# A change to a kernel

A Trainium2 kernel in Tile for eight cores. Each change is traced through the code before it is run; then its result is given, and at the end why.

## The inputs

From the reference program:

~~~python
kernel_name = 'mk_macaron_d2_jaxref_r8_7d0402'
~~~

The reference program's inputs, by name, type and shape, before any split over the cores:

~~~text
L0_attn_x: bfloat16 [8, 256, 128]
L0_attn_ln_scale: bfloat16 [128]
L0_attn_ln_bias: bfloat16 [128]
L0_attn_W_hidden: bfloat16 [128, 512]
L0_attn_b_hidden: bfloat16 [512]
L0_attn_W_qk: bfloat16 [128, 128]
L0_attn_b_qk: bfloat16 [128]
L0_attn_os_weight: bfloat16 [2, 128]
L0_attn_os_bias: bfloat16 [2, 128]
L0_attn_W_out: bfloat16 [256, 128]
L0_attn_b_out: bfloat16 [128]
L0_ffn_norm_scale: bfloat16 [128]
L0_ffn_w_router: bfloat16 [8, 128]
L0_ffn_w_up: bfloat16 [8, 512, 128]
L0_ffn_w_down: bfloat16 [8, 128, 256]
L1_attn_wq: bfloat16 [128, 64]
L1_attn_bq: bfloat16 [64]
L1_attn_wk: bfloat16 [128, 64]
L1_attn_bk: bfloat16 [64]
L1_attn_wv: bfloat16 [128, 128]
L1_attn_bv: bfloat16 [128]
L1_attn_wo: bfloat16 [128, 128]
L1_attn_bo: bfloat16 [128]
L1_ffn_norm_scale: bfloat16 [128]
L1_ffn_w_router: bfloat16 [8, 128]
L1_ffn_w_up: bfloat16 [8, 704, 128]
L1_ffn_w_down: bfloat16 [8, 128, 352]
~~~

## The kernel

This version passes the check below.

~~~python
import random
import concourse.bass as bass
from concourse import mybir
F32 = mybir.dt.float32
BF = mybir.dt.bfloat16
HF = mybir.dt.float16
ACT = mybir.ActivationFunctionType
ALU = mybir.AluOpType
ENG = mybir.EngineType
P = 128
E = 8
NA = 6
NB = E - NA
ALL = ("core_a", "core_b", "hbm")
class Tile:
    def __init__(self, pool, shape, dt, name, tag=None, bufs=None, real=None, psum=False):
        self.pool, self.shape, self.dt, self.name = pool, list(shape), dt, name
        self.tag, self.bufs, self.real, self.psum = tag, bufs, real, psum
        self.closed = None
        self.hist = []
        self.ops = []
    def __getitem__(self, idx):
        return View(self, [], self.shape, 0, self.shape[1])[idx]
class View:
    def __init__(self, tile, chain, shape, lo, hi):
        self.tile, self.chain, self.shape, self.lo, self.hi = tile, chain, list(shape), lo, hi
    def __getitem__(self, idx):
        it = idx if isinstance(idx, tuple) else (idx,)
        shape, lo, hi = [], self.lo, self.hi
        for d, n in enumerate(self.shape):
            i = it[d] if d < len(it) else slice(None)
            a, b = (i, i + 1) if isinstance(i, int) else i.indices(n)[:2]
            if not isinstance(i, int):
                shape.append(b - a)
            if d == 1 and not self.chain:
                lo, hi = a, b
        return View(self.tile, self.chain + [("get", idx, {})], shape, lo, hi)
    def rearrange(self, pat, **kw):
        lhs, rhs = (p.split() for p in pat.replace("(", " ( ").replace(")", " ) ").split("->"))
        def groups(tok):
            out, cur = [], None
            for x in tok:
                if x == "(":
                    cur = []
                elif x == ")":
                    out.append(cur)
                    cur = None
                elif cur is None:
                    out.append([x])
                else:
                    cur.append(x)
            return out
        size = dict(kw)
        for names, n in zip(groups(lhs), self.shape):
            known = 1
            for x in names:
                known *= size.get(x, 1)
            for x in names:
                if x not in size:
                    size[x] = n // known
        shape = []
        for names in groups(rhs):
            n = 1
            for x in names:
                n *= size[x]
            shape.append(n)
        return View(self.tile, self.chain + [("rearrange", pat, kw)], shape, self.lo, self.hi)
    def unsqueeze(self, d):
        shape = self.shape[:d] + [1] + self.shape[d:]
        return View(self.tile, self.chain + [("unsqueeze", d, {})], shape, self.lo, self.hi)
    def broadcast_to(self, shape):
        return View(self.tile, self.chain + [("broadcast_to", shape, {})], shape, self.lo, self.hi)
    def size(self):
        n = 1
        for x in self.shape[1:]:
            n *= x
        return n
    def ap(self):
        t = self.tile
        if t.real is None:
            kw = {} if t.tag is None else {"tag": t.tag}
            if t.bufs is not None:
                kw["bufs"] = t.bufs
            t.real = t.pool.tile(t.shape, t.dt, name=t.name, **kw)
        v = t.real
        for what, arg, kw in self.chain:
            v = v[arg] if what == "get" else getattr(v, what)(arg, **kw)
        return v if self.chain else v[:]
class Op:
    __slots__ = ("eng", "emit", "cost", "preds", "succs", "prio", "idx", "start", "end", "news", "tiles", "npred", "est", "est0", "bias", "preads", "key")
LAT = {
    ("PE", "ACT"): 197, ("PE", "DVE"): 196, ("PE", "PE"): 0, ("PE", "POOL"): 196,
    ("ACT", "PE"): 175, ("ACT", "DVE"): 150, ("ACT", "ACT"): 170, ("ACT", "POOL"): 150,
    ("DVE", "PE"): 172, ("DVE", "ACT"): 200, ("DVE", "DVE"): 125, ("DVE", "POOL"): 155,
    ("POOL", "PE"): 110, ("POOL", "DVE"): 75, ("POOL", "ACT"): 110, ("POOL", "POOL"): 98,
}
LOOK = 60
NOISE, SEED = 200, 124976
AHEAD = 4000
ENGINES = ("PE", "ACT", "DVE", "POOL")
FIFO_SLOTS = {"gu": 4, "p0": 1, "p1": 1, "px0": 1, "px1": 1, "s": 6, "h": 6}
class Recorder:
    def __init__(self, nc):
        self.nc = nc
        self.sync = nc.sync
        self.bias = 0
        self.after = None
        self.ops = []
        self.vector = Proxy(self, "DVE", nc.vector)
        self.scalar = Proxy(self, "ACT", nc.scalar)
        self.tensor = Proxy(self, "PE", nc.tensor)
        self.gpsimd = Proxy(self, "POOL", nc.gpsimd)
    def load(self, queue, out, src, ready):
        queue.dma_start(out=out.ap(), in_=src)
        op = Op()
        op.eng, op.emit, op.cost, op.est = "DMA", None, 0, ready
        self.add(op, [], [out])
    def add(self, op, reads, writes):
        op.idx, op.bias, op.est0 = len(self.ops), self.bias, op.est
        op.preads = [v.tile for v in reads if v.tile.psum]
        op.preds, op.succs, op.news = {}, [], []
        op.tiles = []
        for v, w in [(v, False) for v in reads] + [(v, True) for v in writes]:
            t = v.tile
            for lo, hi, p, pw in t.hist:
                if p is not op and lo < v.hi and v.lo < hi and (w or pw):
                    raw = pw and not w
                    op.preds[p] = max(op.preds.get(p, 0), 1 if raw else 0)
        for v, w in [(v, False) for v in reads] + [(v, True) for v in writes]:
            v.tile.hist.append((v.lo, v.hi, op, w))
            if not v.tile.ops or v.tile.ops[-1] is not op:
                v.tile.ops.append(op)
            op.tiles.append(v.tile)
        if self.after is not None:
            op.preds.setdefault(self.after, 0)
        self.ops.append(op)
        return op
    def special(self, eng, emit, cost, reads, writes):
        op = Op()
        op.eng, op.emit, op.cost, op.est = eng, emit, cost, 0
        return self.add(op, reads, writes)
    def schedule(self, look, ahead, noise, seed):
        ops = self.ops
        for op in ops:
            op.npred, op.succs, op.est = len(op.preds), [], op.est0
            op.start = op.end = None
            for t in op.tiles:
                t.readers = {}
            for p in op.preds:
                p.succs.append(op)
        def lat(p, q):
            if p.eng == q.eng and not q.preds.get(p):
                return 0
            return LAT.get((p.eng, q.eng), 0)
        for op in reversed(ops):
            op.prio = op.cost + max((s.prio + lat(op, s) for s in op.succs), default=0)
        rng = random.Random(seed)
        for op in ops:
            op.key = op.prio + ahead * op.bias + noise * rng.random()
        slots = {k: [] for k in FIFO_SLOTS}
        placed = set()
        queue = {k: [] for k in FIFO_SLOTS if k != "gu" and k not in "sh"}
        seen = set()
        for op in ops:
            for t in op.tiles:
                if t.tag in queue and id(t) not in seen:
                    seen.add(id(t))
                    queue[t.tag].append(t)
        free = {e: 0.0 for e in ENGINES}
        ready = {e: [] for e in ENGINES}
        order = []
        def release(op):
            for s in op.succs:
                s.npred -= 1
                if s.npred == 0:
                    enter(s)
        def enter(op):
            if op.eng == "DMA":
                op.start = op.end = max([op.est] + [p.end + op.cost for p in op.preds])
                release(op)
                return
            op.est = max([op.est] + [p.end + lat(p, op) for p in op.preds])
            ready[op.eng].append(op)
        for op in [op for op in ops if op.npred == 0]:
            enter(op)
        def earliest(op):
            t0 = max(op.est, free[op.eng])
            for t in op.preads:
                for e, o in t.readers.items():
                    if e != op.eng:
                        t0 = max(t0, o.end + LAT[e, op.eng])
            for t in op.tiles:
                if t.tag in slots and id(t) not in placed:
                    if t.tag in queue and queue[t.tag][0] is not t:
                        return None
                    held = slots[t.tag]
                    if len(held) >= FIFO_SLOTS[t.tag]:
                        old = held[-FIFO_SLOTS[t.tag]]
                        for o in old.ops:
                            if o.end is None:
                                return None
                            t0 = max(t0, o.end + lat(o, op))
            return t0
        left = sum(op.eng != "DMA" for op in ops)
        while left:
            best = None
            for e in ENGINES:
                cand = [(earliest(op), op) for op in ready[e]]
                cand = [c for c in cand if c[0] is not None]
                if not cand:
                    continue
                first = min(c[0] for c in cand)
                t0, op = max((c for c in cand if c[0] <= first + look), key=lambda c: c[1].key)
                if best is None or t0 < best[0]:
                    best = (t0, op)
            assert best is not None, "no operation can go"
            t0, op = best
            ready[op.eng].remove(op)
            op.start, op.end = t0, t0 + op.cost * (1.6 if op.eng == "PE" and t0 < 4500 else 1)
            free_before = free[op.eng]
            free[op.eng] = op.end
            for t in op.tiles:
                if t.tag in slots and id(t) not in placed:
                    placed.add(id(t))
                    slots[t.tag].append(t)
                    if t.tag in queue:
                        queue[t.tag].pop(0)
            for t in op.preads:
                t.readers[op.eng] = op
            if op.eng == "PE":
                gap = t0 - free_before
                if t0 > 5000 and gap > 200 and all(o.end is not None and o.end <= free_before for t in slots["gu"][-4:] for o in t.ops):
                    order.append(int((gap - 60) / 68))
            order.append(op)
            release(op)
            left -= 1
        return order
def cost_of(eng, method, out, reads, kw):
    n = out.size()
    aps = sum(isinstance(kw.get(k), View) for k in ("scalar", "scalar1", "scalar2", "scale", "bias"))
    wide = any(v.tile.dt == F32 for v in reads + [out])
    psum = any(v.tile.psum for v in reads)
    if eng == "PE":
        f32 = any(v.tile.dt == F32 and not v.tile.psum for v in reads)
        return max(n * 0.52 * (2 if f32 and method == "transpose" else 4 if f32 else 1), 14)
    if eng == "ACT":
        return 52 + n * 0.833 + 93 * aps + (42 if not psum else 0)
    if eng == "DVE":
        if method == "memset":
            return 10 + n
        if method == "reciprocal":
            return 62 + n * 6.35
        if method == "bn_stats":
            return 202
        fast = not psum and (not wide or method in ("tensor_copy", "tensor_scalar"))
        if method == "tensor_copy" and not wide:
            fast = True
        return 65 + n * 1.042 * (0.5 if fast else 1) + 61 * aps
    if method == "memset":
        return 135
    if method == "affine_select":
        return 123 + n * 0.89
    if method == "tensor_copy":
        return 171 + n * 0.74
    if kw.get("op") is not None and kw.get("op") == ALU.pow:
        return 505
    if n <= 8:
        return 150 + 80 * (aps > 0)
    return 130 + n * 2.25
class Proxy:
    def __init__(self, rec, eng, real):
        self.rec, self.eng, self.real = rec, eng, real
    def __getattr__(self, method):
        def call(*args, **kw):
            if args:
                kw = dict(kw, out=args[0])
                if method == "transpose":
                    kw["in_"], kw["identity"] = args[1], args[2]
            if method == "memset":
                kw["value"] = args[1]
            writes = [kw[k] for k in ("out", "accum_out") if isinstance(kw.get(k), View)]
            reads = [v for k, v in kw.items() if isinstance(v, View) and k not in ("out", "accum_out")]
            op = Op()
            op.eng, op.est = self.eng, 0
            op.cost = cost_of(self.eng, method, kw["out"], reads, kw)
            def emit():
                real = {k: v.ap() if isinstance(v, View) else v for k, v in kw.items()}
                fn = getattr(self.real, method)
                if method == "memset":
                    return fn(real["out"], real["value"])
                if method == "transpose":
                    return fn(real["out"], real["in_"], real["identity"])
                if method == "matmul":
                    return fn(real.pop("out"), **real)
                return fn(**real)
            op.emit = emit
            self.rec.add(op, reads, writes)
            if self.eng == "PE":
                t = kw["out"].tile
                if kw.get("start", True) and t.closed is not None:
                    op.preds.setdefault(t.closed, 0)
                if kw.get("stop", True):
                    t.closed = op
        return call
class Pool:
    def __init__(self, pool, psum=False, now=False):
        self.pool, self.psum, self.now = pool, psum, now
    def tile(self, shape, dt, name, tag=None, bufs=None):
        t = Tile(self.pool, shape, dt, name, tag, bufs, psum=self.psum)
        if self.now:
            t.real = self.pool.tile(shape, dt, name=name)
        return t
def input_shard_spec():
    return {
        "L0_attn_x": (ALL, None, None),
        "L1_ffn_w_up": (ALL, None, None),
        "L1_ffn_w_down": (ALL, None, None),
    }
def kernel(tc, ins, outs):
    nc0 = tc.nc
    nc = Recorder(nc0)
    out = outs[0]
    with (
        tc.sbuf_pool(name="const", bufs=1) as cp0,
        tc.sbuf_pool(name="stat", bufs=3) as sp0,
        tc.sbuf_pool(name="work", bufs=2) as wp0,
        tc.psum_pool(name="psum", bufs=1) as pp0,
    ):
        cp, sp, wp, pp = Pool(cp0, now=True), Pool(sp0), Pool(wp0), Pool(pp0, psum=True)
        def chain(t, shape, dt, name):
            return pp.tile(shape, dt, name=name, tag=f"p{t}", bufs=1)
        def wide(t, shape, dt, name):
            return pp.tile(shape, dt, name=name, tag=f"px{t}", bufs=1)
        def bulk(shape, dt, name):
            return pp.tile(shape, dt, name=name, tag="gu", bufs=4)
        row1 = lambda k: ins[k].rearrange("(a d) -> a d", a=1)
        junk = cp.tile([P, 1], F32, name="junk")
        nc.vector.memset(junk[:], 1.0)
        nc.scalar.activation(out=junk[:], in_=junk[:], func=ACT.Silu)
        def load(out, src, ready, q=nc0.sync):
            nc.load(q, out, src, ready)
        xb = cp.tile([P, 2, P], BF, name="xb")
        load(xb[:], ins["L0_attn_x"][0].rearrange("(t p) d -> p t d", p=P), 2350)
        rows = [cp.tile([9, P], BF, name=f"rows{l}") for l in range(2)]
        load(rows[0][0:8], ins["L0_ffn_w_router"][:, :], 2700, nc0.scalar)
        load(rows[0][8:9], row1("L0_ffn_norm_scale"), 3500, nc0.scalar)
        up0 = [cp.tile([P, 2, 2, 2, P], BF, name=f"up0_{j}") for j in range(4)]
        dn0 = [cp.tile([P, 2, 256], BF, name=f"dn0_{j}") for j in range(4)]
        for j in range(4):
            es = slice(2 * j, 2 * j + 2)
            load(
                up0[j][:].rearrange("p e k c d -> p (e k) (c d)"),
                ins["L0_ffn_w_up"][es].rearrange("e (k p c) d -> p (e k) (c d)", p=P, c=2),
                3440 + 1190 * j,
            )
            load(dn0[j][:], ins["L0_ffn_w_down"][es].rearrange("e d h -> d e h"), 3840 + 1190 * j)
        wh = cp.tile([P, 512], BF, name="wh")
        load(wh[:], ins["L0_attn_W_hidden"][:, :], 7810)
        wqk = cp.tile([P, P], BF, name="wqk")
        load(wqk[:], ins["L0_attn_W_qk"][:, :], 8000)
        rowb = cp.tile([7, P], BF, name="rowb")
        col = {}
        r = 0
        for key, ap, n in (
            ("lns", row1("L0_attn_ln_scale"), 1),
            ("lnb", row1("L0_attn_ln_bias"), 1),
            ("bqk", row1("L0_attn_b_qk"), 1),
            ("osw", ins["L0_attn_os_weight"][:, :], 2),
            ("osb", ins["L0_attn_os_bias"][:, :], 2),
        ):
            load(rowb[r : r + n, :], ap, 9000)
            col[key] = r
            r += n
        brow = cp.tile([1, 1024], BF, name="brow")
        load(brow[:, 0:512], row1("L0_attn_b_hidden"), 9330)
        up1 = cp.tile([88, 2, 4, P], BF, name="up1")
        load(
            up1[:].rearrange("p k c d -> p k (c d)"),
            ins["L1_ffn_w_up"][0].rearrange("(k p c) d -> p k (c d)", k=2, c=4),
            10250,
        )
        dn1 = cp.tile([P, 352], BF, name="dn1")
        load(dn1[:], ins["L1_ffn_w_down"][0], 10520)
        wout = cp.tile([P, 2, P], BF, name="wout")
        load(wout[:], ins["L0_attn_W_out"].rearrange("(c p) d -> p c d", p=P), 10880)
        load(brow[:, 512:640], row1("L0_attn_b_out"), 10880)
        load(rows[1][0:8], ins["L1_ffn_w_router"][:, :], 11250)
        load(rows[1][8:9], row1("L1_ffn_norm_scale"), 11620)
        wqkvb = cp.tile([P, 256], BF, name="wqkvb")
        wqkv = cp.tile([P, 256], HF, name="wqkv")
        load(wqkvb[:, 0:64], ins["L1_attn_wq"][:, :], 12090)
        load(wqkvb[:, 64:128], ins["L1_attn_wk"][:, :], 12460)
        load(wqkvb[:, 128:256], ins["L1_attn_wv"][:, :], 12930)
        wob = cp.tile([P, P], BF, name="wob")
        wo = cp.tile([P, P], HF, name="wo")
        load(wob[:], ins["L1_attn_wo"][:, :], 13310)
        load(brow[:, 640:704], row1("L1_attn_bq"), 13510)
        load(brow[:, 704:768], row1("L1_attn_bk"), 13890)
        load(brow[:, 768:896], row1("L1_attn_bv"), 14270)
        load(brow[:, 896:1024], row1("L1_attn_bo"), 14650)
        ones = cp.tile([P, P], F32, name="ones")
        nc.vector.memset(ones[:], 1.0)
        idf = cp.tile([P, P], F32, name="idf")
        nc.gpsimd.affine_select(out=idf[:], in_=ones[:], pattern=[[1, P]], compare_op=ALU.is_equal, fill=0.0, base=0, channel_multiplier=-1)
        idb = cp.tile([P, P], BF, name="idb")
        nc.vector.tensor_copy(out=idb[:], in_=idf[:])
        idh = cp.tile([P, P], HF, name="idh")
        nc.vector.tensor_copy(out=idh[:], in_=idf[:])
        mhalf = cp.tile([P, 1], F32, name="mhalf")
        nc.vector.memset(mhalf[:], -0.5)
        invd = cp.tile([P, P], F32, name="invd")
        nc.gpsimd.memset(invd[:], 1.0 / P)
        FF = (1.0 + 1e-6) ** -0.5
        FA = (1.0 + 1e-5) ** -0.5
        nsc = [cp.tile([P, 1], F32, name=f"nsc{l}") for l in range(2)]
        wc = [cp.tile([P, 8], F32, name=f"wc{l}") for l in range(2)]
        wrm = cp.tile([P, P], BF, name="wrm")
        nc.vector.memset(wrm[:], 1.0)
        def keep_warm(n, src=None):
            src = wrm[:] if src is None else src
            w = bulk([P, P], F32, "warm")
            for _ in range(n):
                nc.tensor.matmul(w[:], lhsT=src, rhs=src, start=True, stop=True)
        def router_consts(l):
            vp = bulk([P, 9], BF, "vp")
            nc.tensor.transpose(vp[:], rows[l][:, :], idb[0:9, 0:9])
            nc.vector.tensor_scalar(out=nsc[l][:], in0=vp[:, 8:9], scalar1=FF, scalar2=None, op0=ALU.mult)
            w = cp.tile([P, 8], F32, name=f"wsc{l}")
            nc.vector.tensor_scalar(out=w[:], in0=vp[:, 0:8], scalar1=nsc[l][:], scalar2=0.5 if l else 1.0, op0=ALU.mult, op1=ALU.mult)
            yield
            mp = bulk([P, 8], F32, "mp")
            nc.tensor.matmul(mp[:], lhsT=invd[:], rhs=w[:], start=True, stop=True)
            nc.vector.scalar_tensor_tensor(out=wc[l][:], in0=mp[:], scalar=-1.0, in1=w[:], op0=ALU.mult, op1=ALU.add)
        X = [None, None]
        upT0 = [cp.tile([P, 2, 2, P], HF, name=f"upT0_{e}") for e in range(E)]
        dnT0 = [cp.tile([P, 2, 2, P], HF, name=f"dnT0_{j}") for j in range(E // 2)]
        def prep_up(e, new):
            ps = new([P, 4, P], BF, "tps")
            for k in range(2):
                for c in range(2):
                    nc.tensor.transpose(ps[:, 2 * k + c], up0[e // 2][:, e % 2, k, c], idb[:])
            nc.vector.tensor_copy(out=upT0[e][:].rearrange("p a b c -> p (a b c)"), in_=ps[:].rearrange("p a b -> p (a b)"))
        def prep_dn(j, new):
            ps = new([P, 4, P], BF, "tpd")
            for i in range(2):
                dv = dn0[j][:, i].rearrange("d (p c) -> d c p", c=2)
                for c in range(2):
                    nc.tensor.transpose(ps[:, 2 * i + c], dv[:, c], idb[:])
            nc.scalar.copy(out=dnT0[j][:].rearrange("p a b c -> p (a b c)"), in_=ps[:].rearrange("p a b -> p (a b)"))
        gathered = cp.tile([P, 1], F32, name="gathered")
        mine1 = cp.tile([P, 9, P], HF, name="mine1")
        every1 = cp.tile([P, E, 9, P], HF, name="every1")
        def prep1():
            nc.gpsimd.memset(mine1[96:128, 8], 0.0)
            nc.gpsimd.memset(mine1[:, 2, 96:128], 0.0)
            nc.gpsimd.memset(mine1[:, 5, 96:128], 0.0)
            dp = cp.tile([P, 352], BF, name="dp")
            nc.gpsimd.tensor_copy(out=dp[:].rearrange("d (c p) -> d c p", c=4), in_=dn1[:].rearrange("d (p c) -> d c p", c=4))
            for k in range(2):
                ps = bulk([P, 4, 88], BF, "tps")
                for c in range(4):
                    nc.tensor.transpose(ps[:, c], up1[:, k, c], idb[0:88, 0:88])
                nc.vector.tensor_copy(
                    out=mine1[:, 3 * k : 3 * k + 3].rearrange("p a b -> p (a b)")[:, 0:352],
                    in_=ps[:].rearrange("p a b -> p (a b)"),
                )
            ps2 = bulk([P, 3, P], BF, "tps2")
            for c in range(3):
                n = P if c < 2 else 96
                nc.tensor.transpose(ps2[0:n, c], dp[:, c * P : c * P + n], idb[:])
            nc.scalar.copy(out=mine1[:, 6:8], in_=ps2[:, 0:2])
            nc.scalar.copy(out=mine1[0:96, 8], in_=ps2[0:96, 2])
            def gather():
                with tc.collective(replica_groups=[list(range(8))], shared_outs=[every1.real[:]], sems=1) as cc:
                    (recv,) = cc.sems
                    cc.remote_dma_broadcast_einops(
                        every1.real[:].rearrange("p r a b -> p r (a b)"),
                        mine1.real[:].rearrange("p a b -> p (a b)"),
                        remote_sem=recv, repeat="R p f -> S p R f",
                    )
                    cc.wait_inc(recv, 16, acquire=[every1.real[:]])
            nc.special("POOL", gather, 100, [mine1[:]], [gathered[:]])
            op = Op()
            op.eng, op.emit, op.cost, op.est = "DMA", None, 9000, 0
            nc.add(op, [gathered[:]], [every1[:]])
        def moments(t):
            st = sp.tile([P, 6], F32, name=f"st{t}")
            nc.vector.bn_stats(out=st[:], in_=X[t][:])
            mv = sp.tile([P, 2], F32, name=f"mv{t}")
            nc.vector.bn_aggr(out=mv[:], in_=st[:])
            return mv
        def rpow(t, mv, eps, name, k=1.0):
            a = sp.tile([P, 1], F32, name=f"{name}a{t}")
            if k == 1.0:
                nc.vector.tensor_scalar(out=a[:], in0=mv[:, 1:2], scalar1=eps, scalar2=None, op0=ALU.add)
            else:
                nc.vector.tensor_scalar(out=a[:], in0=mv[:, 1:2], scalar1=eps, scalar2=k, op0=ALU.add, op1=ALU.mult)
            o = sp.tile([P, 1], F32, name=f"{name}{t}")
            nc.gpsimd.tensor_tensor(out=o[:], in0=a[:], in1=mhalf[:], op=ALU.pow)
            return o
        class Ffn:
            pass
        def normalized(t, mv, r, dt, name):
            xn = wp.tile([P, P], dt, name=f"{name}{t}")
            nc.vector.tensor_scalar(out=xn[:], in0=X[t][:], scalar1=mv[:, 0:1], scalar2=r[:], op0=ALU.subtract, op1=ALU.mult)
            return xn
        dg_ins = {}
        def diag(t, c, e0, n, name):
            dg = wp.tile([P, n, P], HF, name=f"{name}{t}", bufs=2)
            nc.gpsimd.affine_select(
                out=dg[:], in_=c[:, e0 : e0 + n].unsqueeze(2).broadcast_to([P, n, P]),
                pattern=[[0, n], [1, P]], compare_op=ALU.is_equal, fill=0.0, base=0, channel_multiplier=-1,
            )
            return dg
        def ffn_pre(l, t, f):
            mv = moments(t)
            rq = rpow(t, mv, 1e-11 / (1 + 1e-6), "rq")
            f.cb = chain(t, [P, 4, P], F32, "cb")
            nc.tensor.transpose(f.cb[:, 3], X[t][:], idf[:])
            yield
            x32 = wp.tile([P, P], F32, name=f"x32{t}")
            nc.scalar.copy(out=x32[:], in_=f.cb[:, 3])
            yield
            xh = normalized(t, mv, rq, HF, "xh")
            yield
            nc.tensor.matmul(f.cb[:, 0], lhsT=xh[:], rhs=idh[:], start=True, stop=True)
            sc = f.cb[:, 1, 0:8]
            nc.tensor.matmul(sc, lhsT=x32[:], rhs=wc[l][:], start=True, stop=True)
            yield
            xT = wp.tile([P, P], HF, name=f"xT{t}")
            nc.scalar.activation(out=xT[:], in_=f.cb[:, 0], func=ACT.Identity, scale=nsc[l][:])
            f.xT = xT[:]
            mx = sp.tile([P, 8], F32, name=f"mx{t}")
            nc.vector.max(out=mx[:], in_=sc)
            ss = sp.tile([P, 8], F32, name=f"ss{t}")
            nc.vector.tensor_copy(out=ss[:], in_=sc)
            nb = sp.tile([P, 1], F32, name=f"nb{t}")
            th = sp.tile([P, 8], F32, name=f"th{t}")
            mk = sp.tile([P, 8], F32, name=f"mk{t}")
            c = sp.tile([P, 8], F32, name=f"c{t}")
            if l == 0:
                nc.vector.tensor_tensor(out=nb[:], in0=mx[:, 0:1], in1=mx[:, 1:2], op=ALU.add)
                nc.vector.scalar_tensor_tensor(out=nb[:], in0=nb[:], scalar=-0.5, in1=rq[:], op0=ALU.mult, op1=ALU.mult)
                yield
                nc.scalar.activation(out=th[:], in_=ss[:], func=ACT.Tanh, scale=rq[:], bias=nb[:])
                yield
                nc.vector.tensor_scalar(out=mk[:], in0=ss[:], scalar1=mx[:, 1:2], scalar2=0.25, op0=ALU.is_ge, op1=ALU.mult)
                nc.vector.scalar_tensor_tensor(out=c[:], in0=th[:], scalar=1.0, in1=mk[:], op0=ALU.add, op1=ALU.mult)
            else:
                nc.vector.scalar_tensor_tensor(out=nb[:], in0=mx[:, 0:1], scalar=-1.0, in1=rq[:], op0=ALU.mult, op1=ALU.mult)
                yield
                nc.scalar.activation(out=th[:], in_=ss[:], func=ACT.Tanh, scale=rq[:], bias=nb[:])
                yield
                nc.vector.tensor_scalar(out=mk[:], in0=ss[:], scalar1=mx[:, 1:2], scalar2=0.5, op0=ALU.is_ge, op1=ALU.mult)
                de = sp.tile([P, 8], F32, name=f"de{t}")
                nc.vector.tensor_scalar(out=de[:], in0=th[:], scalar1=-1.0, scalar2=1.0, op0=ALU.mult, op1=ALU.add)
                nc.vector.reciprocal(out=de[:], in_=de[:])
                ex = sp.tile([P, 8], F32, name=f"ex{t}")
                z = sp.tile([P, 1], F32, name=f"z{t}")
                nc.vector.scalar_tensor_tensor(out=ex[:], in0=th[:], scalar=1.0, in1=de[:], op0=ALU.add, op1=ALU.mult, accum_out=z[:])
                nc.vector.reciprocal(out=z[:], in_=z[:])
                nc.vector.scalar_tensor_tensor(out=c[:], in0=ex[:], scalar=z[:], in1=mk[:], op0=ALU.mult, op1=ALU.mult)
            dg = diag(t, c, NA, NB, "dgb")
            f.dg = diag(t, c, 0, NA, "dga")
            yield
            xp = f.cb[:, 1:3]
            nc.tensor.matmul(xp, lhsT=xh[:], rhs=dg[:], start=True, stop=True)
            yield
            f.xs = wp.tile([P, NB, P], HF, name=f"xs{t}", bufs=2)
            nc.scalar.activation(out=f.xs[:], in_=xp, func=ACT.Identity, scale=nsc[l][:])
            rh = sp.tile([P, 1], F32, name=f"rh{t}")
            nc.gpsimd.tensor_scalar(out=rh[:], in0=mv[:, 1:2], scalar1=1e-5, scalar2=4.0, op0=ALU.add, op1=ALU.mult)
            nc.gpsimd.tensor_tensor(out=rh[:], in0=rh[:], in1=mhalf[:], op=ALU.pow)
            nm = sp.tile([P, 1], F32, name=f"nm{t}")
            nc.gpsimd.tensor_scalar(out=nm[:], in0=mv[:, 0:1], scalar1=rh[:], scalar2=-1.0, op0=ALU.mult, op1=ALU.mult)
            r1 = sp.tile([P, 1], F32, name=f"r1{t}")
            nc.gpsimd.tensor_scalar(out=r1[:], in0=rh[:], scalar1=1.0, scalar2=1.0, op0=ALU.mult, op1=ALU.add)
            f.base = wp.tile([P, P], F32, name=f"base{t}")
            nc.gpsimd.tensor_scalar(out=f.base[:], in0=X[t][:], scalar1=r1[:], scalar2=nm[:], op0=ALU.mult, op1=ALU.add)
            yield
        def weights(l, e, kind, c):
            if l == 0:
                return (upT0[e][:, 0, c], upT0[e][:, 1, c], dnT0[e // 2][:, e % 2, c])[kind]
            return every1[:, e, 3 * kind + c]
        def ffn_bulk(l, t, f, out=None):
            nch = 2 if l == 0 else 3
            wide_ya = wide(t, [P, 4, P], F32, "ya")
            ya = [wide_ya[:, e] for e in range(4)] + [f.cb[:, 0], f.cb[:, 1]]
            y = f.cb[:, 3]
            yas = wp.tile([P, NA, P], HF, name=f"yas{t}", bufs=2)
            ngr = nch * E // 4
            hs = {}
            f.turn = None
            us = {}
            def mm(gr):
                ch = [divmod(4 * gr + i, nch) for i in range(4)]
                g = bulk([P, 4, P], F32, "g")
                u = bulk([P, 4, P], F32, "u")
                nc.after = f.turn
                for i, (e, c) in enumerate(ch):
                    nc.tensor.matmul(g[:, i], lhsT=weights(l, e, 1, c), rhs=f.xT, start=True, stop=True)
                nc.after = nc.ops[-1]
                for i, (e, c) in enumerate(ch):
                    nc.tensor.matmul(u[:, i], lhsT=weights(l, e, 0, c), rhs=f.xT if e < NA else f.xs[:, e - NA], start=True, stop=True)
                nc.after, f.turn = None, nc.ops[-1]
                s = wp.tile([P, 4, P], HF, name="s", tag="s", bufs=6)
                nc.scalar.activation(out=s[:], in_=g[:], func=ACT.Silu)
                us[gr] = u, s
            def mul(gr):
                u, s = us.pop(gr)
                h = wp.tile([P, 4, P], HF, name="h", tag="h", bufs=6)
                nc.vector.tensor_tensor(out=h[:], in0=u[:], in1=s[:], op=ALU.mult)
                hs[gr] = h
            def down(gr):
                h = hs.pop(gr)
                if gr == ngr - 1:
                    for e in range(NA):
                        nc.tensor.matmul(y, lhsT=f.dg[:, e], rhs=yas[:, e], start=(l == 0 and e == 0), stop=False)
                for i in range(4):
                    e, c = divmod(4 * gr + i, nch)
                    k = 96 if c == 2 else P
                    w = weights(l, e, 2, c)[0:k]
                    if e < NA:
                        nc.tensor.matmul(ya[e], lhsT=h[0:k, i], rhs=w, start=(c == 0), stop=(c == nch - 1))
                    else:
                        nc.tensor.matmul(y, lhsT=h[0:k, i], rhs=w, start=(l == 1 and e == NA and c == 0), stop=(e == E - 1 and c == nch - 1))
                    if (e, c) == (3, nch - 1):
                        nc.scalar.copy(out=yas[:, 0:4], in_=wide_ya[:])
                    if (e, c) == (NA - 1, nch - 1):
                        nc.scalar.copy(out=yas[:, 4:6], in_=f.cb[:, 0:2])
            mm(0)
            yield
            mul(0)
            yield
            for gr in range(ngr - 1):
                mm(gr + 1)
                yield
                down(gr)
                yield
                mul(gr + 1)
                yield
            down(ngr - 1)
            if out is None:
                X[t] = wp.tile([P, P], F32, name=f"X{t}", tag=f"X{t}")
                out = X[t][:]
            nc.vector.tensor_tensor(out=out, in0=y, in1=f.base[:], op=ALU.add)
        def run(it):
            for _ in it:
                pass
        def lnT(t, eps, dt, f, scale=None, bias=None):
            mv = moments(t)
            r = rpow(t, mv, eps, "ra")
            yield
            xn = normalized(t, mv, r, dt, "xnb")
            yield
            f.cb = chain(t, [P, 4, P], F32, "cbb")
            nc.tensor.matmul(f.cb[:, 0], lhsT=xn[:], rhs=(idb if dt == BF else idh)[:], start=True, stop=True)
            yield
            xT = wp.tile([P, P], dt, name=f"xTb{t}")
            if scale is not None:
                nc.scalar.activation(out=xT[:], in_=f.cb[:, 0], func=ACT.Identity, scale=scale, bias=bias)
            else:
                nc.scalar.copy(out=xT[:], in_=f.cb[:, 0])
            f.xT = xT
            yield
        a0 = {}
        def attn0_pre(t, f):
            yield from lnT(t, 1e-10 / (1 + 1e-5), BF, f, lnsf[:], C("lnb"))
            xT = f.xT
            qk = f.cb[:, 1]
            nc.tensor.matmul(qk, lhsT=wqk[:], rhs=xT[:], start=True, stop=True)
            vg = wide(t, [P, 4, P], F32, "vg")
            nc.tensor.matmul(vg[:, 0:2], lhsT=oneb[0:1, :], rhs=brow[:, 0:256], start=True, stop=False)
            nc.tensor.matmul(vg[:, 0:2], lhsT=xT[:], rhs=wh[:, 0:256], start=False, stop=True)
            for c in range(2):
                nc.tensor.matmul(vg[:, 2 + c], lhsT=brow[:, 256 + c * P : 384 + c * P], rhs=oneb[0:1, :], start=True, stop=False)
                nc.tensor.matmul(vg[:, 2 + c], lhsT=wh[:, 256 + c * P : 384 + c * P], rhs=xT[:], start=False, stop=True)
            yield
            qks = wp.tile([P, P], F32, name=f"qks{t}")
            nc.scalar.activation(out=qks[:], in_=qk, func=ACT.Silu, bias=C("bqk"))
            yield
            nc.vector.tensor_scalar(out=a0["k"][:, t], in0=qks[:], scalar1=C("osw", 1), scalar2=C("osb", 1), op0=ALU.mult, op1=ALU.add)
            nc.vector.tensor_scalar(out=a0["q"][:, t], in0=qks[:], scalar1=osn[:, 0:1], scalar2=osn[:, 1:2], op0=ALU.mult, op1=ALU.add)
            v = wp.tile([P, 4, P], BF, name=f"vgs{t}")
            nc.scalar.activation(out=v[:], in_=vg[:], func=ACT.Silu)
            a0["vg", t] = v
            yield
        def attn0_post(t, f):
            sm = f.cb[:, 2:4]
            for j in range(2):
                nc.tensor.matmul(sm[:, j], lhsT=a0["k"][:, j], rhs=a0["q"][:, t], start=True, stop=True)
            yield
            rl = wp.tile([P, 2, P], BF, name=f"rl{t}")
            nc.scalar.activation(out=rl[:], in_=sm, func=ACT.Relu)
            yield
            at = wp.tile([P, 2, P], BF, name=f"at{t}")
            nc.vector.tensor_tensor(out=at[:], in0=rl[:], in1=rl[:], op=ALU.mult)
            yield
            y = f.cb[:, 0]
            nc.tensor.matmul(y, lhsT=oneb[0:1, :], rhs=brow[:, 512:640], start=True, stop=False)
            op = wide(t, [P, 2, P], F32, "op")
            for c in range(2):
                for j in range(2):
                    nc.tensor.matmul(op[:, c], lhsT=a0["vg", j][:, c], rhs=at[:, j], start=(j == 0), stop=(j == 1))
            yield
            o = wp.tile([P, 2, P], BF, name=f"o{t}")
            nc.vector.tensor_tensor(out=o[:], in0=op[:], in1=a0["vg", t][:, 2:4], op=ALU.mult)
            yield
            for c in range(2):
                nc.tensor.matmul(y, lhsT=o[:, c], rhs=wout[:, c], start=False, stop=(c == 1))
            yield
            a = wp.tile([P, P], F32, name=f"X{t}", tag=f"X{t}")
            nc.vector.tensor_tensor(out=a[:], in0=y, in1=X[t][:], op=ALU.add)
            X[t] = a
        prods = {}
        def attn1(t):
            f = Ffn()
            yield from lnT(t, 1e-5, HF, f)
            qp = wide(t, [P, 256], F32, "qp")
            nc.tensor.matmul(qp[:], lhsT=oneb[0:1, :], rhs=brow[:, 640:896], start=True, stop=False)
            nc.tensor.matmul(qp[:], lhsT=f.xT[:], rhs=wqkv[:], start=False, stop=True)
            yield
            mn = wp.tile([P, P], F32, name=f"mn{t}")
            nc.vector.tensor_scalar(out=mn[:], in0=qp[:, 0:P], scalar1=-1.0, scalar2=1e-30, op0=ALU.mult, op1=ALU.max)
            rl = wp.tile([P, P], F32, name=f"rlq{t}")
            nc.scalar.activation(out=rl[:], in_=qp[:, 0:P], func=ACT.Relu)
            yield
            de = wp.tile([P, P], F32, name=f"den{t}")
            nc.scalar.activation(out=de[:], in_=mn[:], func=ACT.Silu)
            si = wp.tile([P, P], F32, name=f"si{t}")
            nc.scalar.activation(out=si[:], in_=mn[:], func=ACT.Silu, scale=-1.0)
            v = wp.tile([P, P], F32, name=f"vv{t}")
            nc.scalar.copy(out=v[:], in_=qp[:, P:256])
            ph = wp.tile([P, P], F32, name=f"phi{t}")
            def phi(lo, hi):
                d, p = de[:, lo:hi], ph[:, lo:hi]
                nc.vector.reciprocal(out=d, in_=d)
                nc.vector.scalar_tensor_tensor(out=p, in0=si[:, lo:hi], scalar=-1.0, in1=d, op0=ALU.mult, op1=ALU.mult)
                nc.vector.tensor_tensor(out=p, in0=p, in1=rl[:, lo:hi], op=ALU.add)
            yield
            phi(64, 128)
            yield
            pr = wp.tile([P, 576], HF, name=f"prod{t}")
            kk = ph[:, 64:128].rearrange("p (h f) -> p f h", f=4)
            qq = ph[:, 0:64].rearrange("p (h f) -> p f h", f=4)
            for q in range(4):
                (nc.gpsimd if q == 0 else nc.vector).tensor_tensor(
                    out=pr[:, q * P : q * P + P].rearrange("p (h g) -> p h g", g=8),
                    in0=kk[:, q].unsqueeze(2).broadcast_to([P, 16, 8]),
                    in1=v[:].rearrange("p (h g) -> p h g", g=8),
                    op=ALU.mult,
                )
            nc.gpsimd.tensor_copy(out=pr[:, 512:576].rearrange("p (f h) -> p f h", f=4), in_=kk)
            yield
            phi(0, 64)
            prods[t] = pr
            yield
            ks = f.cb[:, 1, 0:64]
            kv = wide(t, [P, 512], F32, "kv")
            for s in range(t + 1):
                m = tri if s == t else oneh
                nc.tensor.matmul(ks, lhsT=m[:], rhs=prods[s][:, 512:576], start=(s == 0), stop=(s == t))
                nc.tensor.matmul(kv[:], lhsT=m[:], rhs=prods[s][:, 0:512], start=(s == 0), stop=(s == t))
            yield
            qk = wp.tile([P, 64], F32, name=f"qkp{t}")
            nc.vector.tensor_tensor(out=qk[:].rearrange("p (f h) -> p f h", f=4), in0=ks.rearrange("p (f h) -> p f h", f=4), in1=qq, op=ALU.mult)
            z = sp.tile([P, 16], F32, name=f"zz{t}")
            nc.vector.tensor_reduce(out=z[:], in_=qk[:].rearrange("p (f h) -> p h f", f=4), axis=mybir.AxisListType.X, op=ALU.add)
            nc.vector.tensor_scalar(out=z[:], in0=z[:], scalar1=1e-6, scalar2=None, op0=ALU.add)
            nc.vector.reciprocal(out=z[:], in_=z[:])
            qz = wp.tile([P, 4, 16], F32, name=f"qz{t}")
            nc.vector.tensor_tensor(out=qz[:], in0=qq, in1=z[:].unsqueeze(1).broadcast_to([P, 4, 16]), op=ALU.mult)
            w = wp.tile([P, 4, P], HF, name=f"num{t}")
            nc.vector.tensor_tensor(
                out=w[:].rearrange("p f (h g) -> p (f h) g", g=8),
                in0=kv[:].rearrange("p (f g) -> p f g", g=8),
                in1=qz[:].rearrange("p f h -> p (f h)").unsqueeze(2).broadcast_to([P, 64, 8]),
                op=ALU.mult,
            )
            yield
            tp = f.cb[:, 2]
            for i in range(4):
                nc.tensor.matmul(tp, lhsT=w[:, i], rhs=idh[:], start=(i == 0), stop=(i == 3))
            yield
            oT = wp.tile([P, P], HF, name=f"oT{t}")
            nc.scalar.copy(out=oT[:], in_=tp)
            yield
            y = f.cb[:, 3]
            nc.tensor.matmul(y, lhsT=oneb[0:1, :], rhs=brow[:, 896:1024], start=True, stop=False)
            nc.tensor.matmul(y, lhsT=oT[:], rhs=wo[:], start=False, stop=True)
            yield
            a = wp.tile([P, P], F32, name=f"X{t}", tag=f"X{t}")
            nc.vector.tensor_tensor(out=a[:], in0=y, in1=X[t][:], op=ALU.add)
            X[t] = a
        fA, fB = Ffn(), Ffn()
        pA, pB = ffn_pre(0, 0, fA), ffn_pre(0, 1, fB)
        rc = router_consts(0)
        b = ffn_bulk(0, 0, fA)
        def wconv():
            nc.scalar.copy(out=wqkv[:], in_=wqkvb[:])
            nc.scalar.copy(out=wo[:], in_=wob[:])
        def late_consts():
            vpb = bulk([P, 7], BF, "vpb")
            nc.tensor.transpose(vpb[:], rowb[:, :], idb[0:7, 0:7])
            nc.vector.tensor_copy(out=vecb[:], in_=vpb[:])
            nc.vector.tensor_scalar(out=lnsf[:], in0=C("lns"), scalar1=FA, scalar2=None, op0=ALU.mult)
            for i, k in enumerate(("osw", "osb")):
                nc.vector.tensor_scalar(out=osn[:, i : i + 1], in0=C(k), scalar1=1.0 / 256, scalar2=None, op0=ALU.mult)
        tri = cp.tile([P, P], HF, name="tri")
        nc.gpsimd.affine_select(out=tri[:], in_=ones[:], pattern=[[1, P]], compare_op=ALU.is_ge, fill=0.0, base=0, channel_multiplier=-1)
        oneb = cp.tile([P, P], BF, name="oneb")
        nc.gpsimd.memset(oneb[:], 1.0)
        oneh = cp.tile([P, P], HF, name="oneh")
        nc.gpsimd.memset(oneh[:], 1.0)
        vecb = cp.tile([P, 7], F32, name="vecb")
        C = lambda k, i=0: vecb[:, col[k] + i : col[k] + i + 1]
        lnsf = cp.tile([P, 1], F32, name="lnsf")
        osn = cp.tile([P, 2], F32, name="osn")
        a0["q"] = cp.tile([P, 2, P], BF, name="qT")
        a0["k"] = cp.tile([P, 2, P], BF, name="kT")
        keep_warm(28)
        for t in range(2):
            X[t] = wp.tile([P, P], F32, name=f"X{t}", tag=f"X{t}")
            nc.vector.tensor_copy(out=X[t][:], in_=xb[:, t])
        w0, w1 = (lambda *a: wide(0, *a)), (lambda *a: wide(1, *a))
        run(rc)
        prep_up(0, w0)
        prep_up(1, w1)
        prep_dn(0, w0)
        prep_up(2, bulk)
        prep_up(3, w1)
        prep_up(4, w1)
        prep_up(5, bulk)
        prep_dn(1, w1)
        prep_up(6, bulk)
        prep_up(7, w1)
        prep_dn(2, w1)
        prep_dn(3, w1)
        nc.bias = 1
        run(pA)
        run(b)
        nc.bias = 0
        run(pB)
        run(ffn_bulk(0, 1, fB))
        late_consts()
        run(router_consts(1))
        wconv()
        prep1()
        aA, aB = Ffn(), Ffn()
        nc.bias = 1
        run(attn0_pre(0, aA))
        nc.bias = 0
        run(attn0_pre(1, aB))
        run(attn0_post(0, aA))
        run(attn0_post(1, aB))
        def ffn(l, t, out=None):
            f = Ffn()
            nc.bias = int(t == 0)
            run(ffn_pre(l, t, f))
            run(ffn_bulk(l, t, f, out))
            nc.bias = 0
        mine = [cp.tile([P, P], BF, name=f"mine{t}") for t in range(2)]
        for l in range(2):
            for t in range(2):
                ffn(l, t)
        for t in range(2):
            nc.bias = int(t == 0)
            run(attn1(t))
        for t in range(2):
            ffn(1, t, mine[t][:])
        every = [cp.tile([P, 8, P], BF, name=f"every{t}") for t in range(2)]
        def send(t):
            def go():
                with tc.collective(replica_groups=[list(range(8))], shared_outs=[every[t].real[:]], sems=1) as cc:
                    (recv,) = cc.sems
                    cc.remote_dma_broadcast_einops(every[t].real[:], mine[t].real[:], remote_sem=recv, repeat="R p f -> S p R f")
                    cc.wait_inc(recv, 16, acquire=[every[t].real[:]])
                nc0.sync.dma_start(out=out[:, t * P : (t + 1) * P].rearrange("r p d -> p r d"), in_=every[t].real[:])
            nc.special("POOL", go, 100, [mine[t][:]], [every[t][:]])
        send(0)
        send(1)
        order = nc.schedule(LOOK, AHEAD, NOISE, SEED)
        with tc.manual_schedule(engines={ENG.PE, ENG.Activation, ENG.DVE, ENG.Pool}):
            for op in order:
                if isinstance(op, int):
                    w = pp0.tile([P, P], F32, name="warm", tag="gu", bufs=4)
                    for _ in range(op):
                        nc0.tensor.matmul(w[:], lhsT=wrm.real[:], rhs=wrm.real[:], start=True, stop=True)
                else:
                    op.emit()
~~~

## The check

Each version is built for the chip and then run in the instruction-level simulator with its race detector on. The run must end, and the outputs must be finite and agree with the reference within bounds. A version can fail by a data race, a semaphore race, a deadlock, NaN or inf, wrong values, a read of memory that it has not written, or a refusal by the build. The simulator fills memory that was never written with NaN and refuses most reads of bytes that still belong to an earlier tile. Tile gives a tile its slot at its first write; tiles of one tag take their slots in the order in which the code first writes them, while other ready work may be reordered; a deadlock over slots is found when the kernel is built.

## Change 1, to the kernel above

~~~diff
--- before.py
+++ after.py
@@ -868,13 +868,18 @@
             run(attn1(t))
         for t in range(2):
             ffn(1, t, mine[t][:])
-        every = [cp.tile([P, 8, P], BF, name=f"every{t}") for t in range(2)]
+        every = [cp.tile([P, 8, P], BF, name=f"all{t}") for t in range(2)]
+        final = {}
         def send(t):
             def go():
-                with tc.collective(replica_groups=[list(range(8))], shared_outs=[every[t].real[:]], sems=1) as cc:
-                    (recv,) = cc.sems
-                    cc.remote_dma_broadcast_einops(every[t].real[:], mine[t].real[:], remote_sem=recv, repeat="R p f -> S p R f")
-                    cc.wait_inc(recv, 16, acquire=[every[t].real[:]])
+                if t == 0:
+                    final["cm"] = tc.collective(replica_groups=[list(range(8))], shared_outs=[e.real[:] for e in every], sems=2)
+                    final["cc"] = final["cm"].__enter__()
+                cc = final["cc"]
+                cc.remote_dma_broadcast_einops(every[t].real[:], mine[t].real[:], remote_sem=cc.sems[t], repeat="R p f -> S p R f")
+                cc.wait_inc(cc.sems[t], 16, acquire=[every[t].real[:]])
+                if t == 1:
+                    final["cm"].__exit__(None, None, None)
                 nc0.sync.dma_start(out=out[:, t * P : (t + 1) * P].rearrange("r p d -> p r d"), in_=every[t].real[:])
             nc.special("POOL", go, 100, [mine[t][:]], [every[t][:]])
         send(0)
~~~

### Trace

1. The diff, hunk by hunk.
 - `name=f"every{t}"` becomes `name=f"all{t}"`: two const-pool tiles [P, 8, P] BF, 2048 bytes per partition each.
 - `final = {}` is a Python dictionary shared by both `go` closures.
 - In `go`, two collectives with `sems=1` become one with `sems=2` and `shared_outs` naming both tiles. It is entered by hand when t is 0 and left by hand when t is 1.
 - The broadcast and `wait_inc` use `cc.sems[t]`. The output DMA for t = 0 is now issued while the collective is open; for t = 1 it still follows the exit.

2. Rename. The old t = 1 name was "every1", which is also the name of `every1 = cp.tile([P, E, 9, P], HF, name="every1")`.
 - That tile takes 8 * 9 * 128 * 2 = 18432 bytes and holds the layer-1 weights. `weights(1, ...)` reads it until the last `down` of `ffn(1, 1)`.
 - If the tag follows the name, the old small tile lived in the weights' only slot (`bufs=1`) and had to wait for those reads to end.
 - The names "all0" and "all1" occur nowhere else, so each tile has its own slot under either reading of the tag.
 - This matters here, because the collective now claims `every[1]` at t = 0, before `ffn(1, 1)` has finished with the weights. A shared slot would then hold the claim behind reads emitted after it. With the new name nothing earlier owns those bytes.

3. Space. Growth is at most 2048 bytes.
 - The large const tiles are every1 at 18432, up0 at 8192, upT0 at 8192, dn0 at 4096, dnT0 at 4096 and every at 4096. The rest are about 2 KiB or less each.
 - The work tiles are mostly 256 to 1536 bytes times two, with s and h at 6 * 1024 each. The sum is far below about 208 KiB.

4. Does `go` for t = 0 run before t = 1? If not, `final["cc"]` raises a KeyError.
 - `go` runs from `op.emit()` in schedule order, and the two specials share no tile: `[mine[0][:]], [every[0][:]]` against `[mine[1][:]], [every[1][:]]`. No predecessor edge links them.
 - The order therefore rests on readiness. send(0) enters `ready["POOL"]` once the add into mine[0] is placed, and send(1) once mine[1] is.
 - The work of `ffn(1, 0)` carries `nc.bias = 1`, worth 4000 in the key; `ffn(1, 1)` carries 0. The turns of tile 0 come first, and tile 1 trails.
 - Once send(0) is ready, Pool has at most short work of tile 1 before it, and the last group of tile 1 issues nothing on Pool. So send(0) is placed before mine[1] is finished.
 - `schedule` looks at tags, costs and object identity, never at names of const tiles. The op count and the random draws are as before, so the placement does not move. This closes.

5. Do the handles exist at entry? `shared_outs=[e.real[:] for e in every]` needs `real` for both tiles at t = 0. `cp` is built with `now=True`, so `t.real = self.pool.tile(...)` ran when each tile was declared. The list `every` is complete before `send(0)` is recorded. This holds.

6. Semaphore values. In the first trip every core broadcasts mine[0] to eight receivers with `remote_sem=cc.sems[0]`, then waits for 16 on that semaphore.
 - In the last trip the same happens on `cc.sems[1]`. Each semaphore serves one round with one wait of 16, the amount that one round met with the old `recv`.
 - Could a fast core's round 1 satisfy a slow core's round-0 wait? It increments a different semaphore, so it cannot. The Trainium skill's DMA page warns that two DMAs in flight sharing one semaphore can let a wait pass early; here the rounds are apart.

7. May a fast core write all1 on a slow core too early? Entry offers both tiles to the peers at t = 0.
 - all1 has no earlier reader or writer on any core; its only local reader is the output DMA after the round-1 wait.
 - A remote write to it at any time after entry harms nothing. No second offer of the buffer is needed, since all0 and all1 are each written once.

8. Deadlock across cores. Each core issues its round-0 broadcast before its round-0 wait, both on Pool in program order, and the same for round 1.
 - Between the rounds, Pool may still have work for tile 1. A core blocked at the first wait needs only the peers' mine[0], and mine[0] needs nothing from round 1.
 - The exit comes after the second wait, on all eight cores alike. No cycle appears.

9. What sits inside the open collective? The remaining operations of `ffn(1, 1)` on PE, ACT, DVE and perhaps Pool are emitted between `__enter__` and `__exit__`, among them the DVE add that writes mine[1].
 - Is the read of mine[1] by the second broadcast still ordered after that add? The tracker records accesses per instruction, and the broadcast names `mine[t].real[:]` as its source, as the first one does.
 - Only if the collective suspended dependency tracking for everything inside would this fail. No printed line does so; `tile_critical` is a separate construct and is not used. The builder's collective code is left out, so this stays a residual risk.

10. The t = 0 output DMA now precedes the exit. `nc0.sync.dma_start(... in_=every[t].real[:])` reads all0 on the SP queue.
 - Remote writes must have landed first. `cc.wait_inc(cc.sems[t], 16, acquire=[every[t].real[:]])` comes before it and names exactly that tile, so the read hangs on the acquire and not on the exit.
 - For t = 0 the acquire lists only all0, so all1 remains with the peers until its own wait.

11. Values. Output rows t * 128 to t * 128 + 127 get all{t}, with the same rearrange and the same dtype. mine[t] is untouched after its broadcast, and nothing else writes it. The exit call with three `None` arguments is the ordinary ending of a context manager.

12. Weighing. No certain fault was found. The riskiest new access is the early claim on `every[1]` while tile 1 is still being computed; the `name=f"all{t}"` line closes it by giving that tile bytes of its own. The riskiest new read is the t = 0 output DMA inside the open collective, closed by the `acquire` on its wait. What remains is whether the builder accepts other engines' work inside a held-open collective, which the printed lines do not forbid. The forecast is a pass.

Verdict before the run: it passes the check (chance of passing: 71 in 100).

### Result

The version passed the check.

## Why change 1 passed

A near version deadlocked:

~~~text
concourse.bass_interp.DeadlockException: Deadlock detected!
Tile every1_202 (needed by I-1916, InstRemoteDMABroadcastHostgenTriggerAnt from kernel.py::877) is waiting for a slot of tag 'every1' (without tag= or offset=, a tile's tag is its name) of pool 'const' (bufs=1); all of that tag's slots are held by every1_187.
If the tiles on a line above must be live at the same time, raise bufs= for their tag or give some of them another tag.
Core 0, ins I-1917, InstRegisterAlu from kernel.py::877 deadlocked waiting for instruction I-1916, InstRemoteDMABroadcastHostgenTriggerAnt from kernel.py::877 to start in instruction I-1917
[cut]
~~~

From that version to this one:

~~~diff
--- before.py
+++ after.py
@@ -869,5 +869,5 @@
         for t in range(2):
             ffn(1, t, mine[t][:])
-        every = [cp.tile([P, 8, P], BF, name=f"every{t}") for t in range(2)]
+        every = [cp.tile([P, 8, P], BF, name=f"all{t}") for t in range(2)]
         final = {}
         def send(t):
~~~

The deciding rule is printed in the message: "without tag= or offset=, a tile's tag is its name". `const` has `bufs=1`, so two tiles of one name share one slot. `every1` is already the name of the layer-1 weight tile, which `weights` reads until the last `down` of `ffn(1, 1)`.

The near version kept `name=f"every{t}"`. Its single collective claims both outputs when `go` enters it for t = 0: counting from the hunk header, the line the message names is the `__enter__()` call. There the trigger I-1916 needs every1_202, while every1_187, the weight tile (the only other tile of that name), holds the slot. Weight reads of tile 1 are still to be emitted after that entry, and what they still need from Pool is queued behind the parked trigger in the order that `manual_schedule` fixes, so the slot cannot be freed first, and the build stops.

In the passing kernel the same clash of names was harmless. Each collective listed only `every[t].real[:]`, so the second `every1` was claimed in `send(1)`, which needs mine[1] and so comes after the last weight read.

Here `name=f"all{t}"` gives both outputs slots of their own, so the early claim waits for no weight read. The deadlock was found while building, so nothing of the near version reached a chip. No chip run is shown for this version.

The trace in hindsight. The forecast was right, and step 2 decided it: it found the shared name, the single slot and the claim placed before the remaining reads.

Step 6 is false in "then waits for 16 on that semaphore", and step 8 in placing the wait "on Pool in program order" and in "A core blocked at the first wait": `cc.wait_inc` by default executes nothing and holds no engine; later accesses to the acquired buffer wait. Step 3 is slightly low in "The rest are about 2 KiB or less each": mine1 takes 9 * 128 * 2 = 2304 bytes.

Step 4 rested on estimated placement and step 9 on builder code that is left out. The pass settles, for the build and the simulator, the order of the two `go` calls and the work inside the open collective. Step 2's "If the tag follows the name" is settled by the message.

To carry over. When a change makes a collective claim a buffer earlier, look up that buffer's tag, by default its name, among all tiles of the pool. With `bufs=1`, a tile of the same name whose reads are emitted after the claim, and depend on work held behind it on its engine, deadlocks the build.
